# A change to a kernel

A Trainium2 kernel in raw Bass. Each change is traced through the code before it is run; then its result is given, and at the end why.

## The inputs

The reference program's inputs, by name, type and shape:

~~~text
L0_attn_x: float32 [1, 8192, 512]
L0_attn_W_in: float32 [512, 1536]
L0_attn_b_in: float32 [1536]
L0_attn_short_w: float32 [1536, 3]
L0_attn_short_b: float32 [1536]
L0_attn_W1: float32 [3, 64]
L0_attn_b1: float32 [64]
L0_attn_f1: float32 [64]
L0_attn_W2: float32 [64, 64]
L0_attn_b2: float32 [64]
L0_attn_f2: float32 [64]
L0_attn_W3: float32 [64, 512]
L0_attn_b3: float32 [512]
L0_attn_filter_bias: float32 [512]
L0_attn_W_out: float32 [512, 512]
L0_attn_b_out: float32 [512]
L0_ffn_controller: float32 [512, 32, 4]
L0_ffn_f1: float32 [512, 32, 4, 32]
L0_ffn_bias: float32 [32, 4, 32]
L0_ffn_f2: float32 [32, 4, 32, 512]
~~~

## The kernel

This version passes the check below. Parts that the changes do not touch are left out, as marked.

~~~python
from contextlib import ExitStack
import concourse.bass as bass
import numpy as np
from concourse import mybir
ALU = mybir.AluOpType
ACT = mybir.ActivationFunctionType
AX = mybir.AxisListType
F32 = mybir.dt.float32
F32R = mybir.dt.float32r
ds = bass.ds
P = 128
L = 8192
D = 512
DT = D // P
# ... lines 15 to 24 left out
ES = 128
EF = 32
GT = 32
G = L // GT
NT = L // P
Q = ES // 4
EPS = 1e-5
ONE = 1
class Semaphores:
    def __init__(self, ctx, nc):
        self.ctx, self.nc, self.new = ctx, nc, []
    def __call__(self, name):
        self.new.append(self.ctx.enter_context(self.nc.semaphore(name)))
        return self.new[-1]
    def start(self, nc):
        new, self.new = self.new, []
        with nc.Block() as block:
            def inc(part):
                def _(eng):
                    for made in new[part::5]:
                        eng.sem_clear(made)
                        eng.sem_inc(made, ONE)
                return _
            for part, on in enumerate((block.sync, block.scalar, block.vector, block.tensor, block.gpsimd)):
                on(inc(part))
class Steps:
    def __init__(self, eng, sem, base=0):
        self.eng, self.sem, self.base, self.n = eng, sem, base, 0
    def __call__(self, ins):
        ins.then_inc(self.sem, 1)
        self.n += 1
        self.eng.wait_ge(self.sem, ONE + self.base + self.n)
def split_high(copy, high, x):
    return copy(high, x)
def split_low(eng, low, x, high):
    return eng.tensor_tensor(low, x, high.bitcast(F32), ALU.subtract)
# ... lines 61 to 64 left out
def pipelined(eng, count, body):
    def step(j, off):
        def at(lag):
            s, use = (off + lag) % 2, j + (off + lag) // 2
            return (s, use) if not isinstance(j, int) or 0 <= 2 * use + s < count else None
        body(at)
    for n in range(-4, 2):
        step(n // 2, n % 2)
    with eng.Fori(1, count // 2 - 2) as j:
        step(j, 0)
        step(j, 1)
    for n in range(count - 4, count + 1):
        step(n // 2, n % 2)
def front_phase(nc, sem, A, S):
# ... lines 79 to 82 left out
    with ExitStack() as ctx:
        def sb(name, shape, dt=F32):
            return ctx.enter_context(nc.sbuf_tensor("p_" + name, shape, dt))
        def ps(name, shape):
            return ctx.enter_context(nc.psum_tensor("p_" + name, shape, F32))
# ... lines 88 to 116 left out
        arg_ps, arg2_ps, red_ok, red2_ok, h1_ok, h2_ok, f_chain, f_turned, ht_ok, h_ps, hs_ok = (
            sem(f"p_{n}") for n in ("arg_ps", "arg2_ps", "red_ok", "red2_ok", "h1_ok", "h2_ok", "f_chain", "f_turned",
                                    "ht_ok", "h_ps", "hs_ok"))
# ... lines 120 to 124 left out
        NW, NK, NF = 1, 6, 12
        sem.start(nc)
        block = ctx.enter_context(nc.Block())
        @block.sync
        def _(sp):
            xs = A["xT"].rearrange("(k p) t -> p k t", p=P)
            x0d = S["X0"].rearrange("(k p) t -> k p t", p=P)
# ... lines 132 to 143 left out
            def load_dft(i):
                if i >= 2:
                    sp.wait_ge(h_ps, ONE + i - 1)
# ... lines 147 to 156 left out
            for h in range(2):
                sp.dma_start(w1[3 * h:3 * h + 3, h * HID:(h + 1) * HID], A["W1"]).then_inc(f_in, 16)
                sp.dma_start(w2[h * HID:(h + 1) * HID, h * HID:(h + 1) * HID], A["W2"]).then_inc(f_in, 16)
                for j, n in enumerate(("b1", "f1", "b2", "f2")):
# ... lines 161 to 170 left out
            def store_s(n):
                i, j, r = n // STAGES, n % STAGES // 2, n % 2
                sp.wait_ge(sout_ok, ONE + n + 1)
                sp.dma_start(S["SV"][:, r * N2 + i * J + j, :], sout[n % NS][:]).then_inc(s_st[n % NS], 16)
            def store_h(i):
                sp.wait_ge(hs_ok, ONE + i + 1)
                for r in range(2):
                    sp.dma_start(S["SH"][:, r * N2 + i * J:r * N2 + (i + 1) * J, :].rearrange("p j (a h) -> p j a h", a=2),
# ... lines 179 to 200 left out
        def _(pool):
            for g in range(NCH + 1):
                c = slice(0, HC if g == 0 else CH)
# ... lines 204 to 208 left out
        def _(pe):
            def unit(g, x):
                u = g * W + x
                w = x % 3 * DT + x // 3
                c = slice(0, HC if g == 0 else CH)
# ... lines 214 to 233 left out
            def stage(i, x):
# ... lines 235 to 246 left out
                if x == STAGES - 1:
                    o.then_inc(h_ps, 1)
# ... lines 249 to 266 left out
            pe.wait_ge(f_in, ONE + 16 * NF)
# ... lines 268 to 283 left out
        def _(act):
            def high(g):
                c = slice(0, HC if g == 0 else CH)
# ... lines 287 to 289 left out
                split_high(nc.scalar.copy, xT_s[g % 2][0][:, :, c], xT[:, :, c]).then_inc(x_high, 1)
            def keep_halo(g, x):
# ... lines 292 to 294 left out
                last = slice(0, HC) if g == 0 else slice(HC, CH)
                nc.scalar.copy(halo[g % 2][:, w, :], pu[(g * W + x) % 3][:, last]).then_inc(halo_ok, 1)
            def tap(i, x):
# ... lines 298 to 308 left out
                nc.scalar.activation(t[r][m % 2][:], pu[(W + n) % 3][:], ACT.Identity, bias=tbias[:, w:w + 1],
                                     scale=taps[:, w, 2:3]).then_inc(t_ok, 1)
                if i + 1 < NCH:
                    keep_halo(i + 1, x)
            def keep_vt(m):
# ... lines 314 to 317 left out
                nc.scalar.copy(vt[i % 2][:, :, k * P:(k + 1) * P], pv[:]).then_inc(vt_ok, 1)
            def keep_s(n):
# ... lines 320 to 322 left out
                nc.scalar.copy(sout[n % NS][:], pz[n % 2][:]).then_inc(sout_ok, 1)
# ... lines 324 to 329 left out
            for c in range(DT):
                split_high(nc.scalar.copy, win_s[0][:, c, :], win[:, c, :]).then_inc(w_high, 1)
# ... lines 332 to 358 left out
        def _(dve):
# ... lines 360 to 365 left out
            step = Steps(dve, bias_step)
            step(dve.tensor_tensor(tsum[:], taps[:, :, 0], taps[:, :, 1], ALU.add))
            step(dve.tensor_tensor(tsum[:], tsum[:], taps[:, :, 2], ALU.add))
            step(dve.tensor_tensor(tbias[:], bin_[:], tsum[:], ALU.mult))
            dve.tensor_tensor(tbias[:], tbias[:], sbias[:], ALU.add).then_inc(ready, 1)
            step(dve.tensor_scalar(nbin[:], bin_[:], -1.0, None, ALU.mult))
# ... lines 372 to 375 left out
            dve.wait_ge(f_in, ONE + 16 * NF)
# ... lines 377 to 381 left out
            def angles(i, n):
# ... lines 383 to 390 left out
                step = Steps(dve, f_chain, (2 * i + n) * 6)
                step(dve.tensor_scalar(arg[:], pf[:, 0, :], par[:, b:b + 1], par[:, f:f + 1], ALU.add, ALU.mult))
                step(dve.tensor_scalar(turns[:], arg[:], float(1 / (2 * np.pi)), magic, ALU.mult, ALU.add))
                step(dve.tensor_scalar(turns[:], turns[:], magic, None, ALU.subtract))
                for c in (c1, c2, c3):
                    step(dve.scalar_tensor_tensor(arg[:], turns[:], -c, arg[:], ALU.mult, ALU.add))
                dve.tensor_scalar(red[:], arg[:], pi, -pi, ALU.min, ALU.max).then_inc((red_ok, red2_ok)[n], 1)
            def taps_add(i, x):
# ... lines 399 to 406 left out
                add(slice(0, N1), B[:, w, N1:HC], 1).then_inc(chain, 1)
                if i + 1 < NCH:
                    dve.wait_ge(halo_ok, ONE + W + n + 1)
                add(slice(N1, CH), U[:, 0:CH - N1], 1).then_inc(chain, 1)
                dve.wait_ge(chain, ONE + base + 2)
                add(slice(HC, CH), U[:, 0:HC], 0).then_inc(chain, 1)
                add(slice(0, HC), B[:, w, :], 0).then_inc(chain, 1)
# ... lines 414 to 420 left out
            def keep_ht(i):
                dve.wait_ge(f_turned, ONE + i + 1)
                if i >= 2:
                    dve.wait_ge(h_ps, ONE + i - 1)
                dve.tensor_copy(ht[i % 2][:].rearrange("p b h j -> p (b h j)"), pf[:, 1, :]).then_inc(ht_ok, 1)
            def keep_hs(i):
                dve.wait_ge(h_ps, ONE + i + 1)
# ... lines 428 to 447 left out
def frequency_phase(nc, sem, A, S):
# ... lines 449 to 452 left out
    with ExitStack() as ctx:
        def sb(name, shape, dt=F32):
            return ctx.enter_context(nc.sbuf_tensor("q_" + name, shape, dt))
        def ps(name, shape):
            return ctx.enter_context(nc.psum_tensor("q_" + name, shape, F32))
# ... lines 458 to 478 left out
        v_ps, v_ok, h_ps, h_high, h_ok, g_ps, g_used, y_ok, z_ps, z_ok = (sem(f"q_{n}") for n in (
            "v_ps", "v_ok", "h_ps", "h_high", "h_ok", "g_ps", "g_used", "y_ok", "z_ps", "z_ok"))
        loaded = [sem(f"q_loaded{s}") for s in range(NA)]
        ones_got = [sem(f"q_ones_got{s}") for s in range(NH)]
        stored = [sem(f"q_stored{s}") for s in range(NZ)]
        sem.start(nc)
        block = ctx.enter_context(nc.Block())
# ... lines 486 to 498 left out
        def _(sp):
            def load(p):
                s = p % NA
                if p >= NA:
                    sp.wait_ge(v_ps, ONE + 2 * (p - NA) + 2)
                    sp.wait_ge(h_ps, ONE + p - NA + 1)
                sp.dma_start(av[s][:], S["SV"][2 * p:2 * p + 2, 0:2 * N2, :].rearrange("a p c -> p a c")
                             ).then_inc(loaded[s], 16)
                sp.dma_start(ah[s][:], S["SH"][2 * p:2 * p + 2, :, :].rearrange("a p c -> p a c")
                             ).then_inc(loaded[s], 16)
            def load_ones(p):
# ... lines 510 to 513 left out
                sp.dma_start(h_b[s][HID:HID + 3, 0:n, :].bitcast(F32),
                             S["ONES"][:, p, 0:n].rearrange("j r a b -> j r (a b)")).then_inc(ones_got[s], 16)
            def store(p):
                s = p % NZ
                sp.wait_ge(z_ok, ONE + 2 * p + 2)
                for r in range(2):
                    sp.dma_start(S["Z"][:, r * SLOTS + 2 * p:r * SLOTS + 2 * p + 2, :], z[s][r * N2:(r + 1) * N2]
                                 ).then_inc(stored[s], 16)
# ... lines 522 to 535 left out
            for j, part in enumerate((0, 0, 1)):
                for a in range(2):
                    sp.dma_start(S["ONES"][j, :, :, a, :],
# ... lines 539 to 550 left out
            for s in range(NZ):
                sp.wait_ge(stored[s], ONE + 32 * len(range(s, PAIRS, NZ)))
        @block.tensor
        def _(pe):
# ... lines 555 to 565 left out
            def spectra(p):
# ... lines 567 to 574 left out
                m.then_inc(h_ps, 1)
# ... lines 576 to 586 left out
            def inverse(p):
# ... lines 588 to 590 left out
                for r in range(2):
                    for a in range(2):
                        c = slice(a * B, (a + 1) * B)
# ... lines 594 to 609 left out
        def _(act):
            act.wait_ge(ones_in, ONE + 16)
            split_high(nc.scalar.copy, ones_s[0][:], ones[:]).then_inc(ones_high, 1)
            act.wait_ge(w_in, ONE + 64)
            split_high(nc.scalar.copy, w_a[:], w_raw[0][:]).then_inc(w_high, 1)
            split_high(nc.scalar.copy, w_b[:], w_raw[1][0:HID + 3, :]).then_inc(w_high, 1)
            def keep_v(p, r):
# ... lines 617 to 619 left out
                nc.scalar.copy(v[p % NV][:, r, :], pv[r][:]).then_inc(v_ok, 1)
            def keep_h(p):
                act.wait_ge(h_ps, ONE + p + 1)
# ... lines 623 to 625 left out
                split_high(nc.scalar.copy, h_a[p % NH][:, 0:n, :], ph[:, 0:n].rearrange("p r a b -> p r (a b)")
                           ).then_inc(h_high, 1)
            def keep_z(p, a):
                act.wait_ge(z_ps, ONE + 2 * p + a + 1)
                if p >= NZ:
                    act.wait_ge(stored[p % NZ], ONE + (p // NZ) * 32)
                nc.scalar.copy(z[p % NZ][:, a, :], pz[a][:]).then_inc(z_ok, 1)
# ... lines 633 to 649 left out
        def _(dve):
# ... lines 651 to 660 left out
            def multiply(p):
# ... lines 662 to 666 left out
                for r, half, dst, to in products(p):
                    k = tile(p, r)
                    dve.wait_ge(g_ps, ONE + k + 1)
                    into = (y[p % NY] if dst is y else y2[p % NT2])[:, to, :]
# ... lines 671 to 676 left out
def output_phase(nc, sem, A, S):
    TILES = N2
# ... lines 679 to 681 left out
    NZ, NR = 3, 6
    with ExitStack() as ctx:
        def sb(name, shape):
            return ctx.enter_context(nc.sbuf_tensor("o_" + name, shape, F32))
        def ps(name, shape):
            return ctx.enter_context(nc.psum_tensor("o_" + name, shape, F32))
        wout = sb("wout", [P, DT, D])
        ctrl = sb("ctrl", [P, DT, ES])
# ... lines 690 to 695 left out
        res = [sb(f"res{s}", [P, D]) for s in range(NR)]
# ... lines 697 to 699 left out
        y_s = [[ctx.enter_context(nc.sbuf_tensor(f"o_y_{n}{s}", [P, DT, P], F32R)) for n in ("high", "low")]
               for s in range(2)]
        wout_s = [ctx.enter_context(nc.sbuf_tensor(f"o_wout_{n}", [P, DT, D], F32R)) for n in ("high", "low")]
# ... lines 703 to 708 left out
        took = [sb(f"took{s}", [P, 4, 2, 2, ES // 2]) for s in range(2)]
        side = sb("side", [P, 2])
        pc = [ps(f"pc{s}", [P, DT, P]) for s in range(2)]
        po = [ps(f"po{s}", [P, D]) for s in range(2)]
        px = ps("px", [P, DT, P])
        pl = ps("pl", [P, P])
        pt = [ps(f"pt{s}", [P, 4, ES]) for s in range(2)]
        consts, eps_ok = sem("o_consts"), sem("o_eps_ok")
        z_in, x0_in = ([sem(f"o_{n}{s}") for s in range(NZ)] for n in ("z_in", "x0_in"))
        x_in, x1_st = ([sem(f"o_{n}{s}") for s in range(NR)] for n in ("x_in", "x1_st"))
        take_st, took_st = sem("o_take_st"), [sem(f"o_took_st{s}") for s in range(2)]
        (c_ps, c_used, gate_ok, offs_ok, y1_ok, y_ok, x_sum, o_ps, res_ok, stats_ok, var_ok, std_ok, inv_ok, norm_ok,
         out_ok, x_turned, xT_ok, l_ps, l_ok, top_ok, take_ok, t_ps, took_ok) = (sem(f"o_{n}") for n in (
             "c_ps", "c_used", "gate_ok", "offs_ok", "y1_ok", "y_ok", "x_sum", "o_ps", "res_ok", "stats_ok", "var_ok",
# ... lines 723 to 728 left out
        block = ctx.enter_context(nc.Block())
        def chosen(n):
# ... lines 731 to 734 left out
        STEPS = range(-1, TILES + 4)
        @block.sync
        def _(sp):
            x0d = S["X0"].rearrange("(k p) (n t) -> n p k t", p=P, t=P)
            xd = A["x"].rearrange("a (p n) d -> (a n) p d", n=N2)
            x1d = S["X1"].rearrange("(p n) d -> n p d", n=N2)
            td = S["TOOK"].rearrange("(u b p) h e -> u p b (h e)", b=4, p=P)
            def load_z(n):
                s = n % NZ
                if n >= NZ:
                    sp.wait_ge(c_ps, ONE + n - NZ + 1)
                sp.dma_start(zin[s][:], S["Z"][n, 0:2 * SLOTS, :].rearrange("(r k) c -> k r c", r=2)
# ... lines 747 to 754 left out
            def load_x(n):
                s = n % NR
                if n >= NR:
                    sp.wait_ge(x1_st[s], ONE + n // NR * 16)
                    sp.wait_ge(x_turned, ONE + n - NR + 1)
                sp.dma_start(res[s][:], xd[n]).then_inc(x_in[s], 16)
            def store_x1(n):
                sp.wait_ge(out_ok, ONE + n + 1)
                sp.dma_start(x1d[n], res[n % NR][:]).then_inc(x1_st[n % NR], 16)
            def store_unit(u):
                sp.wait_ge(take_ok, ONE + UNITS + u + 1)
                sp.dma_start(S["TAKE"][:, u * 2 * UG * GT:(u + 1) * 2 * UG * GT],
# ... lines 767 to 785 left out
            for n in STEPS:
# ... lines 787 to 795 left out
            for s in range(NR):
                sp.wait_ge(x1_st[s], ONE + 16 * len(range(s, TILES, NR)))
# ... lines 798 to 801 left out
        def _(pool):
            nc.gpsimd.memset(eps[:], EPS).then_inc(eps_ok, 1)
            pool.wait_ge(consts, ONE + 16 * NCONST)
            for n in range(TILES):
# ... lines 806 to 810 left out
                pool.wait_ge(x_in[n % NR], ONE + (n // NR + 1) * 16)
                pool.tensor_tensor(res[n % NR][:], res[n % NR][:], bout[:], ALU.add).then_inc(x_sum, 1)
        @block.tensor
        def _(pe):
            pe.wait_ge(consts, ONE + 16 * NCONST)
            def conv(n):
# ... lines 817 to 824 left out
                m.then_inc(c_ps, 1)
            def out(n):
# ... lines 827 to 829 left out
                for k in range(DT):
                    m = product(pe, po[n % 2][:], [h[:, k, :] for h in y_s[n % 2]], [h[:, k, :] for h in wout_s],
                                start=(k == 0), stop=(k == DT - 1))
                m.then_inc(o_ps, 1)
            def turn(n):
                pe.wait_ge(out_ok, ONE + n + 1)
                pe.wait_ge(xT_ok, ONE + n)
                for k in range(DT):
                    m = pe.transpose(px[:, k, :], res[n % NR][:, k * P:(k + 1) * P], ident[:])
# ... lines 839 to 854 left out
            for n in STEPS:
# ... lines 856 to 866 left out
        def _(act):
            act.wait_ge(eps_ok, ONE + 1)
            act.wait_ge(consts, ONE + 16 * NCONST)
            def offset(n):
# ... lines 871 to 873 left out
                for k in range(DT):
                    m = nc.scalar.activation(offs[n % 2][:, k, :], x0[n % NZ][:, k, :], ACT.Copy,
                                             scale=fbias[:, k:k + 1])
# ... lines 877 to 880 left out
            def finish(n):
                act.wait_ge(norm_ok, ONE + n + 1)
                nc.scalar.activation(res[n % NR][:], res[n % NR][:], ACT.Identity, bias=mv[n % 2][:, 3:4],
                                     scale=mv[n % 2][:, 2:3]).then_inc(out_ok, 1)
            def keep_x(n):
# ... lines 886 to 888 left out
                nc.scalar.copy(xT[n % 2][:], px[:]).then_inc(xT_ok, 1)
            def keep_took(u):
# ... lines 891 to 893 left out
                for g in range(2):
                    m = nc.scalar.activation(took[u % 2][:, :, :, g, :], pt[u % 2][:].rearrange("p b (h e) -> p b h e", h=2),
                                             ACT.Copy, scale=side[:, g:g + 1])
                m.then_inc(took_ok, 1)
            def high_y(n):
                act.wait_ge(y_ok, ONE + n + 1)
                if n >= 2:
                    act.wait_ge(o_ps, ONE + n - 1)
                split_high(nc.scalar.copy, y_s[n % 2][0][:], y[n % 2][:]).then_inc(y_high, 1)
            split_high(nc.scalar.copy, wout_s[0][:], wout[:]).then_inc(w_high, 1)
            for n in range(2):
                offset(n)
            for n in STEPS:
# ... lines 907 to 914 left out
                if 0 <= n - 1 < TILES:
                    finish(n - 1)
# ... lines 917 to 919 left out
        def _(dve):
            dve.wait_ge(consts, ONE + 16 * NCONST)
            def gated(n):
                s = n % 2
                dve.wait_ge(c_ps, ONE + n + 1)
# ... lines 925 to 934 left out
            def scale(n):
                x = mv[n % 2]
                dve.wait_ge(std_ok, ONE + n + 1)
                dve.reciprocal(x[:, 2:3], std[n % 2][:]).then_inc(inv_ok, 1)
                dve.wait_ge(inv_ok, ONE + n + 1)
                dve.tensor_scalar(x[:, 3:4], x[:, 0:1], x[:, 2:3], -1.0, ALU.mult, ALU.mult).then_inc(norm_ok, 1)
            def moments(n):
                r = res[n % NR]
                dve.wait_ge(o_ps, ONE + n + 1)
                dve.wait_ge(x_sum, ONE + n + 1)
                dve.tensor_tensor(r[:], po[n % 2][:], r[:], ALU.add).then_inc(res_ok, 1)
                dve.wait_ge(res_ok, ONE + n + 1)
                dve.bn_stats(stats[n % 2][:], r[:]).then_inc(stats_ok, 1)
                dve.wait_ge(stats_ok, ONE + n + 1)
                if n >= 2:
                    dve.wait_ge(out_ok, ONE + n - 1)
                dve.bn_aggr(mv[n % 2][:, 0:2], stats[n % 2][:]).then_inc(var_ok, 1)
            def low_y(n):
                dve.wait_ge(y_high, ONE + n + 1)
                if n >= 2:
                    dve.wait_ge(o_ps, ONE + n - 1)
                split_low(dve, y_s[n % 2][1][:], y[n % 2][:], y_s[n % 2][0][:]).then_inc(y_low, 1)
            def keep_logits(n):
                dve.wait_ge(l_ps, ONE + n + 1)
                dve.tensor_scalar(logit[:, :, n // HALF, n % HALF], pl[:], float(tie[n % HALF]), None, ALU.add
                                  ).then_inc(l_ok, 1)
            def choose(u):
                half, g = u // UNITS, u % UNITS * UG
                by_group = logit[:, g:g + UG, half, :]
                dve.wait_ge(l_ok, ONE + (half + 1) * HALF)
                dve.tensor_reduce(top[u % 2][:], by_group, AX.X, ALU.max).then_inc(top_ok, 1)
                dve.wait_ge(top_ok, ONE + u + 1)
                dve.tensor_tensor(by_group, by_group,
                                  top[u % 2][:].rearrange("p (g a) -> p g a", a=1).to_broadcast([P, UG, GT]),
                                  ALU.is_equal).then_inc(take_ok, 1)
            dve.wait_ge(w_high, ONE + 1)
            split_low(dve, wout_s[1][:], wout[:], wout_s[0][:]).then_inc(w_low, 1)
            for n in STEPS:
                if 0 <= n + 1 < TILES:
                    gated(n + 1)
                if 0 <= n - 1 < TILES:
                    scale(n - 1)
                if 0 <= n + 1 < TILES:
                    low_y(n + 1)
                if 0 <= n < TILES:
                    moments(n)
                if 0 <= n - 3 < TILES:
                    keep_logits(n - 3)
                for u in chosen(n):
                    choose(u)
def experts_phase(nc, sem, A, S):
    GH = P
    NH = G // GH
    EH = ES // 2
    TH = GH * GT // P
    QH = EH // 4
    NF = 4
    STEPS = NH * 2
    NO, NI, NR = 3, 2, 4
    PH = TH // 2
    ND = 3
    NX = 8
    NP = 4
# ... lines 998 to 1015 stand in the diff
        res = [sb(f"res{s}", [P, D]) for s in range(NR)]
# ... lines 1017 to 1029 stand in the diff
        tile_ps, taken_ok = sem("e_tile_ps"), [sem(f"e_taken_ok{s}") for s in range(2)]
        h_ps, hid_ok, o_ok = ([sem(f"e_{n}{s}") for s in range(2)] for n in ("h_ps", "hid_ok", "o_ok"))
        ff_in = [sem(f"e_ff_in{s}") for s in range(NF)]
        o_ps = sem("e_o_ps")
        stored = [sem(f"e_stored{s}") for s in range(NO)]
        inter_in = [sem(f"e_inter_in{s}") for s in range(NI)]
        res_in, res_st = ([sem(f"e_{n}{s}") for s in range(NR)] for n in ("res_in", "res_st"))
        late_in, late_res, late_st = ([sem(f"e_{n}{s}") for s in range(NL)] for n in ("late_in", "late_res", "late_st"))
        c_ps, res_ok, stats_ok, var_ok, std_ok, inv_ok, norm_ok, out_ok = (sem(f"e_{n}") for n in (
            "c_ps", "res_ok", "stats_ok", "var_ok", "std_ok", "inv_ok", "norm_ok", "out_ok"))
        sem.start(nc)
        block = ctx.enter_context(nc.Block())
# ... lines 1042 to 1058 stand in the diff
            return combined(c) + IN_DISPATCH.index(j) if c >= 2 and j in IN_DISPATCH else None
        def in_layers(c, i):
            return combined(c) + len(IN_DISPATCH) + IN_LAYERS.index(i) if c >= 2 and i in IN_LAYERS else None
        @block.sync
        def _(sp):
            sp.dma_start(bias[:], A["ffn_bias"]).then_inc(consts, 16)
            xd = S["X1"].rearrange("(n a p) d -> n p a d", a=2, p=P)
            xr = S["X1"].rearrange("(n p) d -> n p d", p=P)
            td = S["TOOK"].rearrange("(n a p) h e -> n h p a e", a=2, p=P)
            def load_pair(c, j):
                r = j % NX
                if j >= NX:
                    sp.wait_ge(tile_ps, ONE + (c * PH + j - NX + 1) * 2)
                elif c and r < 2:
                    sp.wait_ge(tile_ps, ONE + (c * PH - NX + r + 1) * 2)
                elif c:
                    x = (c + r // 2 - 1) % NO
                    sp.wait_ge(stored[x], stores_before(x, c * QH))
                sp.dma_start(pair_tile(c, j), xd[(c // 2) * PH + j]).then_inc(pair_in[r], 16)
            def load_picks(w):
                if w >= STEPS * PH:
                    return
                c, j = w // PH, w % PH
                if w >= NP:
                    sp.wait_ge(tile_ps, ONE + (w - NP + 1) * 2)
                sp.dma_start(pick[w % NP][:], td[(c // 2) * PH + j, c % 2]).then_inc(pick_in[w % NP], 16)
            def load_weights(n):
                s = n % NF
                if n >= NF:
                    sp.wait_ge(o_ps, ONE + n - NF + 1)
                sp.dma_start(ff[s][:], A["ffn_f"][:, n % Q]).then_inc(ff_in[s], 16)
            def load_tile(m):
                if m >= NT0:
                    return
# ... lines 1093 to 1110 stand in the diff
                sp.dma_start(res_of(m), xr[m]).then_inc(late_res[s], 16)
            for j in range(2):
                load_pair(0, j)
                load_picks(j)
            for c in range(STEPS):
                for j in range(2, NX):
                    load_pair(c, j)
                    if c == 0 and j < NP:
                        load_picks(j)
                if c == 2:
                    for x in range(NO):
                        sp.wait_ge(stored[x], stores_before(x, 2 * QH))
                    for m in range(NI):
                        load_tile(m)
                for j in range(PH):
                    if j + NX < PH:
                        load_pair(c, j + NX)
                    elif c + 1 < STEPS and j < NX + 2:
                        load_pair(c + 1, j - NX)
                    load_picks(c * PH + j + NP)
                    m = in_dispatch(c, j)
                    if m is not None:
                        load_tile(m + NI)
                    if j == PH // 2 and c == 0:
                        for n in range(NF):
                            load_weights(n)
                g0 = (c // 2) * GH
                for i in range(QH):
                    q = (c % 2) * QH + i
# ... lines 1140 to 1161 stand in the diff
        @block.tensor
        def _(pe):
            def dispatch(c, j):
                pe.wait_ge(pair_in[j % NX], ONE + (c * PH // NX + j // NX + 1) * 16)
                pe.wait_ge(pick_in[(c * PH + j) % NP], ONE + ((c * PH + j) // NP + 1) * 16)
                x, chosen = pair_tile(c, j), pick[(c * PH + j) % NP]
                for a in range(2):
                    t = j * 2 + a
                    n = c * TH + t
                    b = n % ND
                    if n >= ND:
                        pe.wait_ge(taken_ok[(n - ND) % 2], ONE + (n - ND) // 2 + 1)
                    if c and t < ND:
                        if b < 2:
                            pe.wait_ge(o_ok[b], ONE + c * QH)
                        else:
                            for s in range(2):
                                pe.wait_ge(hid_ok[s], ONE + c * QH // 2)
# ... lines 1180 to 1187 stand in the diff
                s, w = n % 2, n % NF
                pe.wait_ge(ff_in[w], ONE + (n // NF + 1) * 16)
                pe.wait_ge(hid_ok[s], ONE + n // 2)
                for k in range(DT):
# ... lines 1192 to 1198 stand in the diff
                s, w = n % 2, n % NF
                pe.wait_ge(hid_ok[s], ONE + n // 2 + 1)
                for b in range(2):
                    pe.wait_ge(o_ok[b], ONE + n)
                for e in range(4):
                    r = slice(e * EF, (e + 1) * EF)
                    m = pe.matmul(po[e // 2][:, e % 2, :], hid[s][r, :], ff[w][r, 1, :],
                                  start=True, stop=True)
                m.then_inc(o_ps, 1)
            def combine(m):
# ... lines 1209 to 1215 stand in the diff
                for g in range(4):
                    r = slice(g * GT, (g + 1) * GT)
                    x = pe.matmul(pc[m % 2][r, :], choice[:, r], tile[:, g, :], start=True, stop=True)
                x.then_inc(c_ps, 1)
            for c in range(STEPS):
                for j in range(PH):
                    dispatch(c, j)
                    m = in_dispatch(c, j)
                    if m is not None:
                        combine(m)
                for s in range(2):
                    pe.wait_ge(taken_ok[s], ONE + (c + 1) * TH // 2)
                layer1(c, 0)
                for i in range(QH):
                    if i + 1 < QH:
                        layer1(c, i + 1)
                    layer2(c, i)
                    m = in_layers(c, i)
                    if m is not None:
                        combine(m)
            for m in range(NT0, NT):
                combine(m)
        def keep_tile(eng, copy, c, t):
            n = c * TH + t
            eng.wait_ge(tile_ps, ONE + n + 1)
# ... lines 1241 to 1252 stand in the diff
            act.wait_ge(eps_ok, ONE + 1)
            def root(m):
                act.wait_ge(var_ok, ONE + m + 1)
                nc.scalar.activation(std[m % 2][:], mv[m % 2][:, 1:2], ACT.Sqrt, bias=eps[:]).then_inc(std_ok, 1)
            def finish(m):
                act.wait_ge(norm_ok, ONE + m + 1)
                nc.scalar.activation(res_of(m), res_of(m), ACT.Identity, bias=mv[m % 2][:, 3:4],
                                     scale=mv[m % 2][:, 2:3]).then_inc(out_ok, 1)
# ... lines 1261 to 1267 stand in the diff
                for j in range(PH):
                    keep_tile(act, nc.scalar.copy, c, 2 * j)
                    m = in_dispatch(c, j)
                    if m is not None:
                        close(m)
                for i in range(QH):
                    keep_out(act, nc.scalar.copy, 0, c * QH + i)
# ... lines 1275 to 1280 stand in the diff
        @block.vector
        def _(dve):
            dve.wait_ge(consts, ONE + 16)
            def hidden(c, i):
                n = c * QH + i
                s, q = n % 2, (c % 2) * QH + i
                dve.wait_ge(h_ps[s], ONE + n // 2 + 1)
                dve.tensor_scalar(hid[s][:], ph[s], bias[:, q:q + 1], 0.0, ALU.add, ALU.max
                                  ).then_inc(hid_ok[s], 1)
            def add(m):
                dve.wait_ge(c_ps, ONE + m + 1)
                if m < NT0:
                    dve.wait_ge(res_in[m % NR], ONE + (m // NR + 1) * 16)
                else:
                    dve.wait_ge(late_res[(m - NT0) % NL], ONE + ((m - NT0) // NL + 1) * 16)
                dve.tensor_tensor(res_of(m), pc[m % 2][:], res_of(m), ALU.add).then_inc(res_ok, 1)
            def scale(m):
                x = mv[m % 2]
                dve.wait_ge(std_ok, ONE + m + 1)
                dve.reciprocal(x[:, 2:3], std[m % 2][:]).then_inc(inv_ok, 1)
                dve.wait_ge(inv_ok, ONE + m + 1)
                dve.tensor_scalar(x[:, 3:4], x[:, 0:1], x[:, 2:3], -1.0, ALU.mult, ALU.mult).then_inc(norm_ok, 1)
            def moments(m):
                dve.wait_ge(res_ok, ONE + m + 1)
                dve.bn_stats(stats[m % 2][:], res_of(m)).then_inc(stats_ok, 1)
                dve.wait_ge(stats_ok, ONE + m + 1)
                if m >= 2:
                    dve.wait_ge(out_ok, ONE + m - 1)
# ... lines 1309 to 1315 stand in the diff
                for j in range(PH):
                    keep_tile(dve, dve.tensor_copy, c, 2 * j + 1)
                    m = in_dispatch(c, j)
                    if m is not None:
                        normed(m)
                hidden(c, 0)
                for i in range(QH):
                    if i + 1 < QH:
                        hidden(c, i + 1)
                    keep_out(dve, dve.tensor_copy, 1, c * QH + i)
# ... lines 1326 to 1331 stand in the diff
PHASES = [front_phase, frequency_phase, output_phase, experts_phase]
def program(nc, A, S, phases=None):
    for phase in phases or PHASES:
        with ExitStack() as ctx:
            phase(nc, Semaphores(ctx, nc), A, S)
def constants():
    f = np.float32
    c = {"ident": np.eye(P), "side": np.eye(2)[np.arange(P) // GT % 2]}
    t = (np.arange(L, dtype=f) / f(L - 1)).astype(f)
    ang = (f(2.0 * np.pi) * np.arange(L, dtype=f) / f(L)).astype(f)
    phase = (f(0.0001) * ang).astype(f)
    pos = np.stack([t, np.cos(phase), -np.sin(phase)])[:, ::-1].reshape(3, N1, N2).transpose(0, 2, 1)
    c["pos"] = pos.reshape(3, NCH, 2, CH // 2).transpose(2, 0, 1, 3).reshape(6, NCH, CH // 2)
    delta = np.abs(np.linspace(np.log(0.01) / 0.3, np.log(0.01) / 1.5, D)).astype(f).astype(np.float64)
    dk = delta.reshape(DT, P).T[:, :, None]
    J = CH // N1
    c["damp"] = np.exp(-dk * (np.arange(J)[:, None] + N2 * np.arange(N1)).reshape(-1) / (L - 1))
    c["damp_c"] = np.exp(-dk * np.arange(NCH) * J / (L - 1))
    c["grow"] = np.exp(-dk * (1 - N2 * np.arange(N1) / (L - 1)))
    c["grow_c"] = np.exp(dk * np.arange(N2) / (L - 1))
    n1, n2, k1 = np.arange(N1)[:, None, None], np.arange(N2)[None, :, None], np.arange(SLOTS)[None, None, :]
    th = 2 * np.pi * ((N2 * n1 + n2) * k1 % N) / N
    alt = np.where(np.arange(N1) % 2, -1.0, 1.0)
    re, im = np.cos(th), -np.sin(th)
    im[:, :, 0] = alt[:, None]
    c["dft1"] = np.stack([re, im], axis=2)
    back = np.stack([2 * np.cos(th), -2 * np.sin(th)], axis=0) / 256
    back[0, :, :, 0] = 1 / 256
    back[1, :, :, 0] = alt[:, None] / 256
    c["idft2"] = back.transpose(3, 2, 0, 1)
    a = np.arange(N2)
    w = 2 * np.pi * (np.outer(a, a) % N2) / N2
    C, Sn = np.cos(w), np.sin(w)
    fwd = np.block([[C, -Sn], [Sn, C]])
    inv = np.block([[C, Sn], [-Sn, C]]) / N2
    fwd0 = np.zeros((P, P))
    inv0 = np.zeros((P, P))
    fwd0[:N2, 0] = 1
    fwd0[:N2, N2] = np.where(a % 2, -1.0, 1.0)
    inv0[0, :N2] = 1
    inv0[N2, :N2] = np.where(a % 2, -1.0, 1.0)
    for p in range(1, 32):
        v = 2 * np.pi * a * p / N2
        fwd0[:N2, p], fwd0[:N2, N2 + p] = np.cos(v), -np.sin(v)
        inv0[p, :N2], inv0[N2 + p, :N2] = 2 * np.cos(v), -2 * np.sin(v)
    for p in range(32, 64):
        v = 2 * np.pi * a * (128 + 256 * (p - 32)) / N
        fwd0[N2:, p], fwd0[N2:, N2 + p] = np.cos(v), -np.sin(v)
        inv0[p, N2:], inv0[N2 + p, N2:] = 2 * np.cos(v), -2 * np.sin(v)
    inv0 /= N2
    first = fwd0.copy()
    first[:, N2] = 0
    other = fwd0[:, :N2].copy()
    other[:, 0] = fwd0[:, N2]
    c["fwd"] = np.stack([fwd0, fwd], axis=1)
    c["fwd_h"] = np.stack([first, fwd], axis=1)
    c["fwd_x"] = np.stack([other, fwd[:, :N2]], axis=1)
    parts = [m.reshape(2, N2, P).transpose(1, 0, 2) for m in (inv0, inv)]
    c["inv"] = np.stack([np.concatenate([parts[0], parts[1]]), np.concatenate([parts[1], parts[1]])], axis=1)
    summed = c["dft1"].sum(axis=0).transpose(2, 1, 0).reshape(SLOTS, 2 * N2)
    ones = np.concatenate([np.concatenate([summed[:1] @ first, summed[1:] @ fwd]), np.zeros((SLOTS, N2))], axis=1)
    ones[0, 2 * N2:], ones[1, 2 * N2:] = summed[0] @ other, summed[1] @ fwd[:, :N2]
    c["ones"] = ones.reshape(SLOTS // 2, 2, 3 * N2).transpose(1, 0, 2).reshape(SLOTS, 3 * N2)
    return {k: np.ascontiguousarray(v.astype(f)) for k, v in c.items()}
SCRATCH = {"X0": (D, L),
           "SV": (SLOTS, SPITCH, D), "SH": (SLOTS, 2 * N2, 2 * HID), "ONES": (3, SLOTS // 2, 3, 2, N2), "Z": (N2, ZPITCH, D), "X1": (L, D),
           "TAKE": (ES, L), "TOOK": (L, 2, ES), "I": (G, ES, D)}
def laid_out(inputs):
# ... lines 1400 to 1405 left out
    before = np.concatenate([np.zeros((1, 2, D), x.dtype), x[:-1, -2:]])
    a["L0_attn_xT"] = np.concatenate([before, x], axis=1).transpose(2, 1, 0).reshape(D, L + 2 * N1)
    a["L0_ffn_controller"] = a["L0_ffn_controller"].reshape(D, 4, Q).transpose(0, 2, 1).reshape(D, ES)
# ... lines 1409 to 1413 left out
def build(nc, arrays, debug=(), phases=None):
    A, S = {}, {}
# ... lines 1416 to 1418 left out
    for name, shape in SCRATCH.items():
        kind = "ExternalOutput" if name in debug else "Internal"
        S[name] = nc.dram_tensor("s_" + name, shape, F32, kind=kind).ap()
    S["out"] = nc.dram_tensor("out_0", (1, L, D), F32, kind="ExternalOutput").ap()
    program(nc, A, S, phases)
# ... lines 1424 to 1432 left out
~~~

## The check

Each version is built for the chip and then run in the instruction-level simulator with its race detector on. The run must end, and the outputs must be finite and agree with the reference within bounds. A version can fail by a data race, a semaphore race, a deadlock, NaN or inf, wrong values, a read of memory that it has not written, or a refusal by the build. The simulator fills memory that was never written with NaN and refuses most reads of bytes that still belong to an earlier tile.

## Change 1, to the kernel above

~~~diff
--- before.py
+++ after.py
@@ -998,18 +998,19 @@
     IN_DISPATCH = (3, 6, 9, 12, 15)
     IN_LAYERS = tuple(i for i in range(QH) if i % 3 != 2)
     NT0 = NT // NH
-    NL = 8
-    LW = 5 * D + P
+    NL = 7
+    SPREAD = P // 16
     with ExitStack() as ctx:
         def sb(name, shape, dt=F32):
             return ctx.enter_context(nc.sbuf_tensor("e_" + name, shape, dt))
-        taken = sb("taken", [P, DT * EH * GH])
+        taken = sb("taken", [P, QH, 4 * D])
         bias = sb("bias", [P, Q])
         eps = sb("eps", [P, 1])
         inter = [sb(f"inter{s}", [P, 4, D]) for s in range(NI)]
         xt = [sb(f"xt{s}", [P, 2, D]) for s in range(2)]
         pick = [sb(f"pick{s}", [P, 2, 2 * EH]) for s in range(NP)]
-        ff = [sb(f"ff{s}", [P, 2, D]) for s in range(NF)]
+        weights = sb("ff", [P, NF, 2, D])
+        ff = [weights[:, s] for s in range(NF)]
         hid = [sb(f"hid{s}", [P, GH]) for s in range(2)]
         out = [sb(f"out{s}", [P, 4, D]) for s in range(NO)]
         take = [sb(f"take{s}", [P, P]) for s in range(NI)]
@@ -1017,13 +1018,15 @@
         stats = [sb(f"stats{s}", [P, 6]) for s in range(2)]
         mv = [sb(f"mv{s}", [P, 4]) for s in range(2)]
         std = [sb(f"std{s}", [P, 1]) for s in range(2)]
-        pd = ctx.enter_context(nc.psum_tensor("e_pd", [P, ND, 2, DT, EH, 2], F32))
+        pd = ctx.enter_context(nc.psum_tensor("e_pd", [P, ND, 2, QH, DT, 4, 2], F32))
         pc = [ctx.enter_context(nc.psum_tensor(f"e_pc{s}", [P, D], F32)) for s in range(2)]
-        banks = pd[:].rearrange("p b h k e g -> p (b h) (k e g)")
+        banks = pd[:].rearrange("p b h i k e g -> p (b h) (i k e g)")
         po = [banks[:, 0:2, :], banks[:, 2:4, :]]
         ph = [banks[:, 4 + s, 0:GH] for s in range(2)]
-        rows = taken[:].rearrange("p (k e g) -> p k e g", k=DT, e=EH)
-        late = taken[:, 0:NL * LW].rearrange("p (s w) -> p s w", w=LW)
+        rows = taken[:].rearrange("p i (k e g) -> p i k e g", k=DT, e=4)
+        late = [t[:] for t in out + inter] + [weights[:, 2 * n:2 * n + 2].rearrange("p n a d -> p (n a) d") for n in range(2)]
+        late_take = [pick[s // 2][:, s % 2, :] for s in range(NL)]
+        late_own = [t[:] for t in res] + [t[:, a, :] for t in xt for a in range(2)]
         consts, eps_ok = sem("e_consts"), sem("e_eps_ok")
         pair_in = [sem(f"e_pair_in{s}") for s in range(NX)]
         pick_in = [sem(f"e_pick_in{s}") for s in range(NP)]
@@ -1042,17 +1045,21 @@
         def pair_tile(c, j):
             r = j % NX
             return xt[r][:] if r < 2 else out[(c + r // 2 - 1) % NO][:, r % 2 * 2:r % 2 * 2 + 2, :]
+        def place(t):
+            return slice(4 * SPREAD * (t % 4) + t // 4, 4 * SPREAD * (t % 4) + t // 4 + 3 * SPREAD + 1, SPREAD)
+        def of_tile(m):
+            at = place(m % TH)
+            return slice(m // TH * GH + at.start, m // TH * GH + at.stop, at.step)
         def stores_before(x, quads):
             return ONE + 16 * len(range(x, quads, NO))
         def inter_of(m):
             if m < NT0:
                 return inter[m % NI][:], take[m % NI][:]
-            v = late[:, (m - NT0) % NL, :]
-            return v[:, 0:4 * D].rearrange("p (g d) -> p g d", g=4), v[:, 4 * D:4 * D + P]
+            return late[(m - NT0) % NL], late_take[(m - NT0) % NL]
         def res_of(m):
             if m < NT0:
                 return res[m % NR][:]
-            return late[:, (m - NT0) % NL, 4 * D + P:5 * D + P]
+            return late_own[(m - NT0) % NL]
         def combined(c):
             return (c - 2) * len(IN_DISPATCH + IN_LAYERS)
         def in_dispatch(c, j):
@@ -1093,18 +1100,25 @@
                 s, r = m % NI, m % NR
                 if m >= NI:
                     sp.wait_ge(c_ps, ONE + m - NI + 1)
-                sp.dma_start(inter[s][:], S["I"][4 * m:4 * m + 4].rearrange("g e d -> e g d")
+                sp.dma_start(inter[s][:], S["I"][of_tile(m)].rearrange("g e d -> e g d")
                              ).then_inc(inter_in[s], 16)
                 sp.dma_start(take[s][:], S["TAKE"][:, m * P:(m + 1) * P]).then_inc(inter_in[s], 16)
                 if m >= NR:
                     sp.wait_ge(res_st[r], ONE + m // NR * 16)
                 sp.dma_start(res[r][:], xr[m]).then_inc(res_in[r], 16)
+            def load_stored(m):
+                s = (m - NT0) % NL
+                sp.dma_start(late[s][0:EH], S["I"][of_tile(m), 0:EH].rearrange("g e d -> e g d")).then_inc(late_in[s], 16)
             def load_late(m):
                 s = (m - NT0) % NL
                 if m >= NT0 + NL:
                     sp.wait_ge(c_ps, ONE + m - NL + 1)
                 tile, choice = inter_of(m)
-                sp.dma_start(tile, S["I"][4 * m:4 * m + 4].rearrange("g e d -> e g d")).then_inc(late_in[s], 16)
+                if m >= NT0 + NO:
+                    load_stored(m)
+                for g, p in enumerate(range(P)[place(m % TH)]):
+                    sp.dma_start(tile[EH:ES, g, :], taken[p:p + 1].rearrange("o i (e d) -> o (i e) d", e=4)
+                                 ).then_inc(late_in[s], 16)
                 sp.dma_start(choice, S["TAKE"][:, m * P:(m + 1) * P]).then_inc(late_in[s], 16)
                 if m >= NT0 + NL:
                     sp.wait_ge(late_st[s], ONE + (m - NT0) // NL * 16)
@@ -1140,22 +1154,27 @@
                     n = c * QH + i
                     for b in range(2):
                         sp.wait_ge(o_ok[b], ONE + n + 1)
-                    sp.dma_start(S["I"][g0:g0 + GH, 4 * q:4 * q + 4, :], out[n % NO][:]).then_inc(stored[n % NO], 16)
+                    if c < STEPS - 1:
+                        sp.dma_start(S["I"][g0:g0 + GH, 4 * q:4 * q + 4, :], out[n % NO][:]).then_inc(stored[n % NO], 16)
                     if n + NF < STEPS * QH:
                         load_weights(n + NF)
                     m = in_layers(c, i)
                     if m is not None:
                         load_tile(m + NI)
-            for x in range(NO):
-                sp.wait_ge(stored[x], stores_before(x, STEPS * QH))
-            for s in range(2):
-                sp.wait_ge(h_ps[s], ONE + STEPS * QH // 2)
+                    if c == STEPS - 1 and i == QH // 2:
+                        for x in range(NO):
+                            sp.wait_ge(stored[x], stores_before(x, (STEPS - 1) * QH))
+                        for x in range(NO):
+                            load_stored(NT0 + x)
+            sp.wait_ge(c_ps, ONE + NT0)
+            sp.wait_ge(tile_ps, ONE + STEPS * TH)
+            sp.wait_ge(o_ps, ONE + STEPS * QH)
+            for s in range(NR):
+                sp.wait_ge(res_st[s], ONE + 16 * NT0 // NR)
             for m in range(NT0, NT):
                 load_late(m)
-            for s in range(NR):
-                sp.wait_ge(res_st[s], ONE + 16 * NT0 // NR)
             for s in range(NL):
-                sp.wait_ge(late_st[s], ONE + 16 * (NT - NT0) // NL)
+                sp.wait_ge(late_st[s], ONE + 16 * len(range(s, NT - NT0, NL)))
         @block.gpsimd
         def _(pool):
             nc.gpsimd.memset(eps[:], EPS).then_inc(eps_ok, 1)
@@ -1180,8 +1199,8 @@
                     for k in range(DT):
                         for h in range(2):
                             r = slice(h * 2 * GT, (h + 1) * 2 * GT)
-                            m = pe.matmul(pd[:, b, h, k].rearrange("p e g -> p g e"), x[r, a, k * P:(k + 1) * P],
-                                          chosen[r, a, :].rearrange("p (g e) -> p g e", g=2), start=True, stop=True)
+                            m = pe.matmul(pd[:, b, h, :, k].rearrange("p i e g -> p g i e"), x[r, a, k * P:(k + 1) * P],
+                                          chosen[r, a, :].rearrange("p (g i e) -> p g i e", g=2, e=4), start=True, stop=True)
                     m.then_inc(tile_ps, 1)
             def layer1(c, i):
                 n = c * QH + i
@@ -1192,7 +1211,7 @@
                     for e in range(4):
                         r = slice(e * EF, (e + 1) * EF)
                         m = pe.matmul(ph[s][r, :], ff[w][:, 0, k * P + e * EF:k * P + (e + 1) * EF],
-                                      rows[:, k, 4 * i + e, :], start=(k == 0), stop=(k == DT - 1))
+                                      rows[:, i, k, e, :], start=(k == 0), stop=(k == DT - 1))
                 m.then_inc(h_ps[s], 1)
             def layer2(c, i):
                 n = c * QH + i
@@ -1209,7 +1228,7 @@
                 if m < NT0:
                     pe.wait_ge(inter_in[m % NI], ONE + (m // NI + 1) * 32)
                 else:
-                    pe.wait_ge(late_in[(m - NT0) % NL], ONE + ((m - NT0) // NL + 1) * 32)
+                    pe.wait_ge(late_in[(m - NT0) % NL], ONE + ((m - NT0) // NL + 1) * 96)
                 if m >= 2:
                     pe.wait_ge(res_ok, ONE + m - 1)
                 tile, choice = inter_of(m)
@@ -1241,12 +1260,16 @@
             if c:
                 for s in range(2):
                     eng.wait_ge(h_ps[s], ONE + c * QH // 2)
-            copy(rows[:, :, :, t * 4:(t + 1) * 4].rearrange("p k e (h g) -> p (k e) h g", g=2),
-                 pd[:, n % ND].rearrange("p h k e g -> p (k e) h g")).then_inc(taken_ok[n % 2], 1)
+            copy(rows[:, :, :, :, place(t)].rearrange("p i k e (h g) -> p (i k e) h g", g=2),
+                 pd[:, n % ND].rearrange("p h i k e g -> p (i k e) h g")).then_inc(taken_ok[n % 2], 1)
         def keep_out(eng, copy, b, n):
             eng.wait_ge(o_ps, ONE + n + 1)
-            eng.wait_ge(stored[n % NO], ONE + n // NO * 16)
-            copy(out[n % NO][:, 2 * b:2 * b + 2, :], po[b]).then_inc(o_ok[b], 1)
+            if n < (STEPS - 1) * QH:
+                eng.wait_ge(stored[n % NO], ONE + n // NO * 16)
+                to = out[n % NO][:, 2 * b:2 * b + 2, :]
+            else:
+                to = taken[:, n % QH, 2 * b * D:2 * (b + 1) * D].rearrange("p (e d) -> p e d", e=2)
+            copy(to, po[b]).then_inc(o_ok[b], 1)
         @block.scalar
         def _(act):
             dst = S["out"].rearrange("a (n p) d -> (a n) p d", p=P)
@@ -1261,7 +1284,7 @@
                 act.wait_ge(out_ok, ONE + m + 1)
                 act.dma_start(dst[m], res_of(m)).then_inc(res_st[m % NR] if m < NT0 else late_st[(m - NT0) % NL], 16)
             def close(m):
-                if m:
+                if m and m != NT0:
                     finish(m - 1)
                 root(m)
             for c in range(STEPS):
@@ -1275,6 +1298,7 @@
                     m = in_layers(c, i)
                     if m is not None:
                         close(m)
+            finish(NT0 - 1)
             for m in range(NT0, NT):
                 close(m)
             finish(NT - 1)
@@ -1309,7 +1333,7 @@
                 dve.bn_aggr(mv[m % 2][:, 0:2], stats[m % 2][:]).then_inc(var_ok, 1)
             def normed(m):
                 add(m)
-                if m:
+                if m and m != NT0:
                     scale(m - 1)
                 moments(m)
             for c in range(STEPS):
@@ -1326,6 +1350,7 @@
                     m = in_layers(c, i)
                     if m is not None:
                         normed(m)
+            scale(NT0 - 1)
             for m in range(NT0, NT):
                 normed(m)
             scale(NT - 1)
~~~

### Trace

1. Hunks in order.
 - Setup: NL 8 to 7. `taken` becomes [P,16,2048] and `ff` four views of one tensor. `pd` gains an `i` axis, and late slots alias `out`, `inter`, `weights`, `pick`, `res`, `xt`.
 - `place`/`of_tile` are new; `inter_of`/`res_of` use the aliases.
 - `load_tile` reads `S["I"][of_tile(m)]`. `load_stored` is new, and `load_late` adds four copies out of `taken`.
 - SP loop: no store for c=3, early `load_stored`, new waits before the late loop.
 - PE: dispatch output pattern, `rows[:, i, k, e, :]`, late count 96.
 - `keep_tile` writes `place(t)`; `keep_out` writes `taken` for n>=48.
 - ACT/DVE: `finish(31)` and `scale(31)` move before the late loop.

2. Sizes. QH=16, EH=64, GH=128, TH=32, NT0=32, STEPS=4. `taken` is 16*2048*4 = 131072 bytes, as 4*64*128*4 was. `weights` is 4*4096, as before. `pd` is 3*2*16*4*4*2 = 3072 floats, or 12 KiB and six banks; `pc` takes two more, for all eight. No growth. `late` has 3+2+2 = 7 entries of [P,4,512]. `late_take` reaches `pick[3][:, 0, :]`. `late_own` has eight, of which seven are used.

3. `place(t)`: start 32*(t%4)+t//4, step 8, stop start+25. t=0 gives 0,8,16,24; t=13 gives 35,43,51,59; t=31 gives 103,111,119,127, stop 128. For t=0..31 every one of 128 positions is hit once. `of_tile(63)` ends at 256, the extent of `S["I"]`, so it stays in bounds.

4. Does dispatch land in matching order? `pd[:, b, h, :, k]` has i stride 32, e stride 2, g stride 1. The output "p g i e" is a partition dim plus three, within one 512-float bank. The moving side reads `chosen` as (g i e), and (i e) of 4 equals the old e of 64. `keep_tile` merges (i k e): destination strides 2048, 512, 128 collapse to 256 steps of 128; h steps 16 and g steps 8. The source collapses to 256 steps of 2, with h stepping one bank. Group 2h+g of tile t goes to column start+8(2h+g). Start flags per matmul still open and close at once, and h still separates the banks of the two row tiles, so nothing pending can be cleared.

5. Layer 1 reads `rows[:, i, k, e, :]`, 128 contiguous groups for expert 4i+e. Layer 2 puts column position on output partition, so `S["I"][g0+pos]` holds the permuted group. Global tile m is (c//2)*32+2j+a, and `of_tile` uses m%32 plus 128*(m//32). They agree.

6. Could `keep_out` at c=3 destroy rows still needed? It writes `taken[:, i]` after `eng.wait_ge(o_ps, ONE + n + 1)`. `layer2` waits `hid_ok`, whose `hidden` waited `h_ps` of the same n, so `layer1(c,i)` has finished reading slice i. Any layer 1 in flight ahead reads a later slice. For n=63 there is no later one. The b halves are 0:1024 and 1024:2048, disjoint between ACT and DVE. Earlier writes by the other engine came before the PE's `taken_ok` waits. Ordered throughout.

7. Late data from SBUF. `taken[p:p+1]` viewed as (i e) d runs 64 rows of 512 inside one partition; that is expert 64+4i+e for c=3, matching `tile[EH:ES, g, :]`. Later dims stay in the partition, as the Trainium skill's DMA page demands. The leading size-1 dim faces a [64,512] destination with equal element counts and order; the skill does not say how the builder treats the rank difference, nor a stepped slice, so a small doubt stays. For g, `range(P)[place]` gives the partition of `place`. Are the writes done? SP passes `o_ok[b] >= ONE+64` at n=63, which the loop keeps for c=3.

8. Early `load_stored(32..34)` at c=3, i=8 writes `out[0..2][0:64]`. Last users of `out`: c=2 stores, closed by `stored[x] >= stores_before(x, 48)`; and pair tiles of c=3, read by dispatch. SP has already waited `o_ok >= ONE+57`, which follows `o_ps`, which follows all dispatch on PE. c=3 no longer writes `out`. The DRAM rows 128..255, experts 0..63, came from c=2, whose stores are covered by the same wait. `load_pair(3, ...)` uses `stores_before(x, 48)`, reachable without c=3 stores.

9. Late slots 3..6 and the small aliases. `c_ps >= ONE+32` frees `inter`; 5+11 combines in each of c=2 and 3 make 32. `tile_ps >= ONE+128` frees `xt` and `pick`, whose last loads were consumed. `o_ps >= ONE+64` frees all of `ff`; it also implies the removed `h_ps` waits. `res_st[s] >= ONE+128` frees `res`, with eight stores each of 16. No tensor is refilled before its reader.

10. Counts. `late_in`: 16 (`load_stored`) + 64 + 16 = 96, for m=32..34 with the first 16 early and no repeat, since `load_late` calls `load_stored` only for m>=35. For m=39, slot 0, SP waits `c_ps >= ONE+33`, so combine(32) has passed 96 before further increments; the target is then 192. `late_st`: slots 0..3 get five stores, 4..6 get four, as `len(range(s, 32, 7))` says. `late_res` has one DMA per use.

11. Does the earlier `res_st` wait cause a cycle? It needs `finish(31)`. DVE runs `normed(31)` at c=3, i=15, then `scale(31)`, which needs `std_ok` from `root(31)`; ACT's `close(31)` does that after `finish(30)`, whose norm came from `scale(30)` in `normed(31)` before moments. Then ACT runs `finish(31)`. None of it waits for late data. The old form, with `scale(31)` behind `add(32)`, would have cycled; the move closes it. At m=32 the guards skip the duplicate calls, so `norm_ok` and `out_ok` rise once per tile. At m=33 `scale(32)` and `finish(32)` resume.

12. State reuse at the seam: `moments(32)` overwrites `mv[0]` after `out_ok >= ONE+31`, meaning finish(30) is done. `root(32)` overwrites `std[0]` after `finish(31)`, so after scale(30). Safe. `combine(32)` waits `res_ok >= ONE+31`, freeing `pc[0]`.

13. Late reuse within slots: m=39 writes tile and choice after combine(32) through `c_ps`, and the own rows after `late_st[0] >= ONE+16`. `load_stored` writes partitions 0:64 and the four copies 64:128, each with its own g, so they never overlap.

14. Weighing: no fault found in data, counts or order. Riskiest is the copy from `taken` and the reuse of `out` in the last step, closed by the `o_ok` waits kept at n=63 and n=56. What remains is builder acceptance of the size-1 leading dim and stepped slices. The forecast is a pass.

Verdict before the run: it passes the check (chance of passing: 87 in 100).

### Result

The version passed the check. It also gave the right result on a Trainium2 chip.

## Why change 1 passed

A near version deadlocked:

~~~text
DeadlockException: Deadlock detected!
simulate(): machine quiescent with 6 timeline(s) still parked — deadlock:
  Core 0: SP waits for ACT, ACT waits for DVE, DVE waits for PE, PE waits for SP.
  Core 0: SP is stuck at I-20272 (DMACopy, kernel.py:1114): e_res_st3 (Sem137) is 113 and must be >= 129. ACT I-24431 (DMACopy, kernel.py:1278) would add 16, but comes 1 instruction after I-24429, where ACT is stuck.
  Core 0: ACT is stuck at I-24429 (Activation, kernel.py:1275): e_norm_ok (Sem109) is 32 and must be >= 33. DVE I-25539 (TensorScalarPtr, kernel.py:1318) would add 1, but comes 3 instructions after I-25534, where DVE is stuck; 32 more instructions would add to it.
[cut]
~~~

From that version to this one (the hunks that bear on the fault; 3 others are left out):

~~~diff
--- before.py
+++ after.py
@@ -1278,5 +1285,5 @@
                 act.dma_start(dst[m], res_of(m)).then_inc(res_st[m % NR] if m < NT0 else late_st[(m - NT0) % NL], 16)
             def close(m):
-                if m:
+                if m and m != NT0:
                     finish(m - 1)
                 root(m)
@@ -1292,4 +1299,5 @@
                     if m is not None:
                         close(m)
+            finish(NT0 - 1)
             for m in range(NT0, NT):
                 close(m)
@@ -1326,5 +1334,5 @@
             def normed(m):
                 add(m)
-                if m:
+                if m and m != NT0:
                     scale(m - 1)
                 moments(m)
@@ -1343,4 +1351,5 @@
                     if m is not None:
                         normed(m)
+            scale(NT0 - 1)
             for m in range(NT0, NT):
                 normed(m)
~~~

The weakest point is the handover at tile 32. The late slots now alias `res`, so SP waits `sp.wait_ge(res_st[s], ONE + 16 * NT0 // NR)`, which is 129, before any `load_late`. Slot 3 reaches 129 only when tile 31 has been stored.

In the near version `normed(32)` ran `add(32)` before `scale(31)`. That `add` waits `c_ps`, `combine(32)` waits `late_in`, and SP completes that count only after the `res_st` wait. The message shows this ring: `e_res_st3` is 113, so seven stores of slot 3 are in. ACT is stuck with `e_norm_ok` at 32, needing the 33 of `finish(31)`. DVE is stuck three instructions before the increment, likely in `add(32)`.

Here `scale(NT0 - 1)` and `finish(NT0 - 1)` stand before the late loops, and `if m and m != NT0` keeps them from running twice. Tile 31 is stored without any late load. The rule comes from the code and the message: a wait may not depend on work that its engine feeds only after that wait. Before the change, SP waited for `res_st` only after all `load_late` calls, because the late rows lay in `taken`.

The early `load_stored` calls do not touch this ring: they supply 16 of the 96 that `combine(32)` needs.

The trace in hindsight. Step 11 decided it: it named the same ring, "with `scale(31)` behind `add(32)`", and the lines that open it. The recounts hold: 5+11 combines in each of c=2 and c=3 give 32; `late_in` is 16+64+16 = 96; slots 0 to 3 get five stores and 4 to 6 get four; `res_st` ends at ONE+128. The pass settles the doubt of steps 7 and 14 over the size-1 leading dim and the stepped slices: the build accepts both, and the chip gave the right result. Steps 7 and 14 left that to a guess about the builder. Steps 6 and 8, on reuse of `taken` and `out`, rest on printed waits.

To carry over. When late tiles of a pipelined loop take over buffers of the early tiles, and a load then waits for the last early store, check that the delayed steps of that last early tile are not queued behind work on the first late tile.
